# A change to a kernel

A Trainium2 kernel in raw Bass. Each change is traced through the code before it is run; then its result is given, and at the end why.

## The inputs

From the reference program:

~~~python
kernel_name = 'mk_gnn_ffn_d2_gnn_r32_5ab20e'
~~~

The reference program's inputs, by name, type and shape:

~~~text
x: float32 [3125, 256]
src: int32 [50000]
dst: int32 [50000]
edge_attr_5: float32 [50000, 5]
edge_weight: float32 [50000]
node_type_19: int32 [3125]
L0_gnn_eps: float32 [1]
L0_gnn_w1: float32 [256, 256]
L0_gnn_b1: float32 [256]
L0_gnn_w2: float32 [256, 256]
L0_gnn_b2: float32 [256]
L0_ffn_gate_w: float32 [256, 8]
L0_ffn_gate_b: float32 [8]
L0_ffn_w1: float32 [8, 256, 1024]
L0_ffn_b1: float32 [8, 1024]
L0_ffn_w2: float32 [8, 1024, 256]
L0_ffn_b2: float32 [8, 256]
L1_gnn_Wk: float32 [19, 256, 192]
L1_gnn_bk: float32 [19, 192]
L1_gnn_Wq: float32 [19, 256, 192]
L1_gnn_bq: float32 [19, 192]
L1_gnn_Wv: float32 [19, 256, 192]
L1_gnn_bv: float32 [19, 192]
L1_gnn_Wa: float32 [19, 512, 256]
L1_gnn_ba: float32 [19, 256]
L1_gnn_gamma: float32 [19, 256]
L1_gnn_beta: float32 [19, 256]
L1_gnn_w_time: float32 [32]
L1_gnn_b_time: float32 [32]
L1_ffn_W_fx: float32 [256, 512]
L1_ffn_b_fx: float32 [512]
L1_ffn_W_x: float32 [256, 512]
L1_ffn_b_x: float32 [512]
L1_ffn_W_slice: float32 [64, 64]
L1_ffn_b_slice: float32 [64]
L1_ffn_W_q: float32 [64, 64]
L1_ffn_W_k: float32 [64, 64]
L1_ffn_W_v: float32 [64, 64]
L1_ffn_W_out: float32 [512, 256]
L1_ffn_b_out: float32 [256]
L1_ffn_temperature: float32 [1, 8, 1, 1]
~~~

## The kernel

This version passes the check below. Parts that the changes do not touch are left out, as marked.

~~~python
from contextlib import ExitStack
import concourse.bass as bass
from concourse import mybir
ALU = mybir.AluOpType
ACT = mybir.ActivationFunctionType
AX = mybir.AxisListType
F32 = mybir.dt.float32
BF16 = mybir.dt.bfloat16
I32 = mybir.dt.int32
U32 = mybir.dt.uint32
ds = bass.ds
P = 128
N, D = 3125, 256
NT = 26
TAIL = N - 24 * P
E = 50000
EP, EC = 125, 400
W = 25
NB = 416
U = 4
SL = 4
NG = NB // U
REC = 128
R_EQ, R_META = 64, 96
CC = 10
# ... lines 26 to 32 stand in the diff
EX, F = 8, 1024
CAP = 489
CAPP = 512
H2, G = 8, 64
LN_EPS = 1e-5
BIG = 2.0 ** 100
TWO_PI = 6.283185307179586
MAGIC = 12582912.0
FAR = float(1 << 20)
def build(nc, A, out):
    ctx = ExitStack()
    with ctx:
        ctx.enter_context(nc.allow_non_contiguous_dma(reason="small tables of biases and types"))
        sems = {}
        def sem(name):
            if name not in sems:
                sems[name] = ctx.enter_context(nc.semaphore(name))
            return sems[name]
        def sb(name, shape, dt=F32):
            return ctx.enter_context(nc.sbuf_tensor(name, shape, dt))
        def dram(name, rows, cols):
            return nc.dram_tensor(name, (rows, cols), F32).ap()
# ... lines 55 to 61 stand in the diff
        typ_agg = dram("typ_agg", TT * P, D)
        typ_kvq = dram("typ_kvq", TT * P, KV + DK)
        typ_y = dram("typ_y", TT * P, D)
        X = sb("X", [P, NT, D])
        XN = sb("XN", [P, NT, D])
        BIGR = sb("BIGR", [P, NT * (SROW + D)])
        ACC = BIGR[:, 0:NT * SROW].rearrange("p (t c) -> p t c", c=SROW)
        AGG = BIGR[:, NT * SROW:].rearrange("p (t c) -> p t c", c=D)
        AR = sb("AR", [P, 15600])
        QS = sb("QS", [P, NT, DK])
        M = sb("M", [P, NT, H1])
        META = [sb("META0", [P, NB, 4]), sb("META1", [P, NB, 4])]
        ident = sb("ident", [P, P])
        identb = sb("identb", [P, P], BF16)
        tri = sb("tri", [P, P])
        ones = sb("ones", [P, P])
        iota1 = sb("iota1", [P, P])
        iotaz = sb("iotaz", [P, P])
        pcol = sb("pcol", [P, 1])
        valid = sb("valid", [P, NT])
        win = [sb("win0", [1, NB], I32), sb("win1", [1, NB], I32)]
        slot_e = [sb("slot_e0", [P, EC], I32), sb("slot_e1", [P, EC], I32)]
        mv = sb("mv", [P, NT, 2])
        rs = sb("rs", [P, 4, NT])
        bst = sb("bst", [P, 2, 6])
        slot_m = sb("slot_m", [P, NT], I32)
        rowof_m = sb("rowof_m", [P, NT], I32)
        gate_p = sb("gate_p", [P, NT])
        slot_t = sb("slot_t", [P, NT], I32)
        rowof_t = sb("rowof_t", [P, NT], I32)
        ttype = sb("ttype", [1, TT], I32)
        def ar(off, *shape, dt=F32):
            n = 1
            for k in shape:
                n *= k
            v = AR[:, off:off + n]
            if dt is not F32:
                v = AR[:, off:off + (n // 2 if dt is BF16 else n)].bitcast(dt)
            if len(shape) == 2:
                v = v.rearrange("p (a b) -> p a b", b=shape[1])
            if len(shape) == 3:
                v = v.rearrange("p (a b c) -> p a b c", b=shape[1], c=shape[2])
            return v
        PS = [ctx.enter_context(nc.psum_tensor(f"ps{k}", [P, 512], F32)) for k in range(8)]
        ids = [ar(0, EC, dt=I32), ar(400, EC, dt=I32)]
        wgt = ar(800, EC)
        lo1 = [ar(1200, EC), ar(1600, EC)]
        attr = ar(2000, EC, 5)
        logt = ar(4000, EC * 3)
        SCAN = ar(5200, W, EC)
        MASK = BIGR[:, 0:W * EC].rearrange("p (a b) -> p a b", b=EC)
        hi_i = ar(15200, EC, dt=I32)
        rk = sb("rk", [P, 5, 32])
        rk_i = sb("rk_i", [P, 32], I32)
        tmpf = BIGR[:, 10400:10816]
        jrow = BIGR[0:1, 12000:12416]
        wt_row = sb("wt_row", [P, 2, TD])
        Z0, Z1 = ar(5200, CC * 3, TD), ar(6160, CC * 3, TD)
        RD = [[ar(7200 + 2560 * s + 1280 * o, CC, REC) for o in range(2)] for s in range(2)]
        scst = [[sb(f"scst{s}{o}", [P, CC], I32) for o in range(2)] for s in range(2)]
        def loads_of(eng, ap_row, maxv, etype):
            _, vals = nc.values_load_multi_w_load_instructions(
                ap_row, engines=[etype], min_val=0, max_val=maxv,
                skip_runtime_bounds_check_because="clamped when the table was computed")
            return vals
        ET = mybir.EngineType
        block = ctx.enter_context(nc.Block())
        def bc(ap, shape):
            return ap.to_broadcast(shape)
        def ln_vector(ve, tag):
            for t in range(NT):
# ... lines 133 to 157 left out
        def consts_pool(pool):
# ... lines 159 to 161 left out
            pool.iota(iota1[:, :], [[1, P]], base=1, channel_multiplier=0, allow_small_or_imprecise_dtypes=True)
            pool.iota(iotaz[:, :], [[1, P]], base=0, channel_multiplier=0, allow_small_or_imprecise_dtypes=True)
            pool.iota(pcol[:, :], [[0, 1]], base=0, channel_multiplier=1, allow_small_or_imprecise_dtypes=True)
            pool.iota(jrow, [[1, NB]], base=0, channel_multiplier=0, allow_small_or_imprecise_dtypes=True)
# ... lines 166 to 171 left out
            pool.tensor_copy(identb[:, :], ident[:, :]).then_inc(sem("consts"), 1)
# ... lines 173 to 175 left out
        def loads_sync(sp):
# ... lines 177 to 183 left out
            for k, name in enumerate(("L1_gnn_w_time", "L1_gnn_b_time")):
                sp.dma_start(wt_row[:, k, :], A[name].rearrange("(a n) -> a n", a=1).to_broadcast([P, TD])).then_inc(sem("edges_in"), 16)
            sp.wait_ge(sem("zeros"), 1)
            for tab, rows, cols in ((rec_tab[0], NB * P, REC), (rec_tab[1], NB * P, REC), (moe_in, EX * CAPP, D),
                                    (typ_x, TT * P, D), (typ_agg, TT * P, D)):
                v = zero_view(tab, rows, cols)
                sp.dma_start(v, ZR.unsqueeze(1).to_broadcast([P, v.shape[1], 1024])).then_inc(sem("zeroed"), 16)
# ... lines 191 to 193 left out
        def rank_vector(ve, o):
# ... lines 195 to 199 left out
            ve.tensor_tensor(MASK[0:EP], tmpf[0:EP, 0:EC].unsqueeze(1).to_broadcast([EP, W, EC]),
                             iotaz[0:EP, 0:W].unsqueeze(2).to_broadcast([EP, W, EC]), ALU.is_equal)
# ... lines 202 to 228 left out
            for half in range(2):
                js = slice(208 * half, 208 * half + 208)
                ve.drain()
                ve.tensor_tensor(cmp, rk[0:1, 2, 0:W].unsqueeze(1).to_broadcast([1, 208, W]),
                                 jrow[:, js].unsqueeze(2).to_broadcast([1, 208, W]), ALU.is_le)
# ... lines 234 to 236 left out
            ve.tensor_scalar(win[o][:, :], tmpf[0:1, 0:NB], float(W - 1), None, ALU.min).then_inc(sem("win"), 1)
# ... lines 238 to 248 left out
        def embed_vector(ve):
# ... lines 250 to 256 left out
            def body(i, first):
                for s in range(2):
# ... lines 259 to 264 left out
                    ve.tensor_tensor(Z0[0:EP], logt[0:EP, ds(c * 3 * CC, 3 * CC)].unsqueeze(2).to_broadcast([EP, 3 * CC, TD]),
                                     wt_row[0:EP, 0, :].unsqueeze(1).to_broadcast([EP, 3 * CC, TD]), ALU.mult)
                    ve.drain()
                    ve.tensor_tensor(Z0[0:EP], Z0[0:EP], wt_row[0:EP, 1, :].unsqueeze(1).to_broadcast([EP, 3 * CC, TD]), ALU.add)
# ... lines 269 to 283 left out
        def embed_scalar(act):
            act.wait_ge(sem("edges_in"), 64)
            act.activation(logt[0:EP].rearrange("p (j k) -> p j k", k=3), attr[0:EP, :, 0:3], ACT.Ln, bias=1.0).then_inc(sem("logt"), 1)
            def body(i, first):
                for s in range(2):
                    act.wait_ge(sem("z_ready"), 2 * i + s + 1)
                    z = Z0.rearrange("p (j k) n -> p j k n", k=3)
                    for o, order in enumerate(((1, 0, 2), (2, 0, 1))):
                        for q, k in enumerate(order):
                            ins = act.activation(RD[s][o][0:EP, :, q * TD:(q + 1) * TD], z[0:EP, :, k, :], ACT.Sin)
                    ins.then_inc(sem("sin_done"), 1)
            run(act, NCH, body)
        def scatter_pool(pool):
            pool.wait_ge(sem("win"), 2)
            pool.wait_ge(sem("zeroed"), 16 * 5)
            def body(i, first):
                for s in range(2):
# ... lines 301 to 308 left out
                    pool.nop(nofuse=True)
                    for o in range(2):
                        for k in range(CC):
                            pool.indirect_dma_start(
                                rec_tab[o], bass.IndirectOffsetOnAxis(ap=scst[s][o][:, k:k + 1].bitcast(U32), axis=0),
                                RD[s][o][:, k, :], None, bounds_check=NB * P - 1, oob_is_err=False,
                            ).then_inc(sem(f"rd_sent{s}"), 16)
            run(pool, NCH, body)
        def meta_sync(sp):
            for s in range(2):
                sp.wait_ge(sem(f"rd_sent{s}"), 16 * 2 * CC * NCH)
            for o in range(2):
                v = rec_tab[o].rearrange("(b p) c -> p b c", p=P)
                for q in range(4):
                    bs = slice(104 * q, 104 * q + 104)
                    sp.dma_start(META[o][:, bs, :], v[:, bs, R_META:R_META + 4]).then_inc(sem(f"meta{o}"), 16)
        def pipe(eng, stages):
            lead = max(ahead for ahead, _ in stages)
            def step(i, s):
                for ahead, f in stages:
                    q = s + ahead
                    f(i + q // SL, q % SL)
            def edge(k):
                for ahead, f in stages:
                    if 0 <= k + ahead < NG:
                        f((k + ahead) // SL, (k + ahead) % SL)
            for k in range(-lead, SL):
                edge(k)
            last = (NG - lead) // SL
            with eng.Fori(1, last) as i:
                for s in range(SL):
                    step(i, s)
            for k in range(last * SL, NG):
                edge(k)
        def later(i, least=1):
            return not (isinstance(i, int) and i < least)
        GA = [ar(7200 + 1024 * s, U, D) for s in range(SL)]
        OW = [ar(11296 + 512 * s, U, P) for s in range(SL)]
        MST = [sb(f"mst{s}", [P, U, 4]) for s in range(SL)]
# ... lines 348 to 350 left out
        def l0_pool(pool):
            pool.wait_ge(sem("meta0"), 64)
            pool.wait_ge(sem("xn_tab"), 16)
            def gather(i, s):
                g = SL * i + s
                if later(i):
                    pool.wait_ge(sem("l0_mm"), g - SL + 1)
                pool.tensor_copy(IST[s][:, :], META[0][:, ds(g * U, U), 0].bitcast(I32)).then_inc(sem("ist"), 1)
                pool.wait_ge(sem("ist"), g + 1)
                pool.nop(nofuse=True)
# ... lines 361 to 364 left out
            pipe(pool, [(0, gather)])
        def l0_vector(ve):
# ... lines 367 to 370 left out
            def weights(i, s):
                g = SL * i + s
                if later(i):
                    ve.wait_ge(sem("l0_mm"), g - SL + 1)
                ve.tensor_copy(MST[s][:, :, :], META[0][:, ds(g * U, U), :])
                ve.drain()
                for u in range(U):
                    ins = ve.tensor_scalar(OW[s][:, u, :], iota1[:, :], MST[s][:, u, 1:2], MST[s][:, u, 2:3],
                                           ALU.is_equal, ALU.mult)
# ... lines 380 to 390 left out
            pipe(ve, [(2, weights), (0, add)])
        def l0_tensor(pe):
            def mm(i, s):
# ... lines 394 to 396 left out
                if later(i):
# ... lines 398 to 401 left out
            pipe(pe, [(0, mm)])
# ... lines 403 to 408 left out
        def mlp_sync(sp):
# ... lines 410 to 415 left out
            sp.dma_start(epsc, A["L0_gnn_eps"].rearrange("(a n) -> a n", a=1).to_broadcast([P, 1])).then_inc(sem("mlp_w"), 16)
# ... lines 417 to 458 left out
        def mlp_scalar(act):
            act.wait_ge(sem("mlp_w"), 80)
            def body(i, first):
                for s in range(2):
                    act.wait_ge(sem("mlp_ht"), 2 * i + s + 1)
                    act.activation(HTS[s].rearrange("p k n -> p (k n)"), PS[s][:, 0:D], ACT.Copy).then_inc(sem("mlp_hts"), 1)
                for s in range(2):
                    act.wait_ge(sem("mlp_z"), 2 * i + s + 1)
                    for f in range(2):
                        act.activation(ZTS[s][:, f, :], PS[2 + s][:, f * P:(f + 1) * P], ACT.Relu,
                                       bias=b1c[:, f:f + 1]).then_inc(sem("mlp_zs"), 1)
            run(act, NH, body)
        def place_tensor(pe, tag, OH, n):
            pe.wait_ge(sem(f"oh_{tag}"), 1)
            pe.matmul(PS[0][:, 0:NT * n], tri[:, :], OH, start=True, stop=True)
            pe.matmul(PS[1][:, 0:NT * n], ones[:, :], OH, start=True, stop=True).then_inc(sem(f"cnt_{tag}"), 1)
        def place_vector(ve, tag, OH, n, TOT, INC, EXC):
# ... lines 476 to 526 left out
        def route_scalar(act):
            act.wait_ge(sem("b1T"), 1)
            act.activation(b1T, PS[7][:, 0:64], ACT.Copy).then_inc(sem("b1T_sb"), 1)
            for t in range(NT):
# ... lines 531 to 533 left out
                act.activation(XTG[t % 2].rearrange("p k n -> p (k n)"), PS[t % 2][:, 0:D], ACT.Copy).then_inc(sem("xtg"), 1)
            act.wait_ge(sem("gate_sub"), 1)
            act.activation(T8a, T8a, ACT.Exp).then_inc(sem("gate_exp"), 1)
        def route_vector(ve):
            e_row = iotaz[:, 0:EX].unsqueeze(1).to_broadcast([P, NT, EX])
# ... lines 539 to 546 left out
            ve.tensor_tensor(T8a, LG, R26[:, 0, :].unsqueeze(2).to_broadcast([P, NT, EX]), ALU.subtract).then_inc(sem("gate_sub"), 1)
            ve.tensor_tensor(T8b, LG, R26[:, 0, :].unsqueeze(2).to_broadcast([P, NT, EX]), ALU.is_equal)
# ... lines 549 to 556 left out
            ve.tensor_tensor(OHm, e_row, R26[:, 1, :].unsqueeze(2).to_broadcast([P, NT, EX]), ALU.is_equal)
            ve.drain()
            ve.tensor_tensor(OHm, OHm, valid[:, :].unsqueeze(2).to_broadcast([P, NT, EX]), ALU.mult).then_inc(sem("oh_m"), 1)
# ... lines 560 to 589 left out
        def experts_sync(sp):
# ... lines 591 to 595 left out
            def body(i, first):
                for s in range(2):
                    e = 2 * i + s
                    if not first:
                        sp.wait_ge(sem("ex_y"), 4 * (2 * i + s - 1))
                        sp.nop(nofuse=True)
# ... lines 602 to 604 left out
                for s in range(2):
                    e = 2 * i + s
                    sp.wait_ge(sem("ex_ys"), 4 * (e + 1))
                    sp.nop(nofuse=True)
# ... lines 609 to 637 left out
        def experts_scalar(act):
            act.wait_ge(sem("b1T_sb"), 1)
            def body(i, first):
                for s in range(2):
                    e = 2 * i + s
                    act.activation(b1s[s][:, :], b1T[:, ds(8 * e, 8)], ACT.Copy)
# ... lines 644 to 646 left out
                    act.activation(XET[:, 0, :], PS[0][:, :], ACT.Copy).then_inc(sem("ex_xts"), 1)
                    act.drain()
                    for f in range(8):
# ... lines 650 to 652 left out
                        act.activation(HM[:, f, :], PS[2 + f % 2][:, :], ACT.Relu, bias=b1s[s][:, f:f + 1]).then_inc(sem("ex_hs"), 1)
# ... lines 654 to 677 left out
        def expert_rows_vector(ve):
# ... lines 679 to 686 left out
            for q, (op, lim) in enumerate(((ALU.is_gt, 3.4028234663852886e38), (ALU.is_lt, -3.4028234663852886e38))):
                ve.tensor_scalar(OFF, y, lim, None, op)
                ve.drain()
                ve.copy_predicated(y, OFF, TENK[:, q:q + 1].to_broadcast([P, NT * D]))
# ... lines 691 to 693 left out
            ve.copy_predicated(y, OFF, valid[:, 25:26].to_broadcast([P, NT * D]))
# ... lines 695 to 712 left out
        def types_vector(ve):
            t_row = iotaz[:, 0:T1]
# ... lines 715 to 718 left out
            ve.tensor_tensor(OHt, t_row.unsqueeze(1).to_broadcast([P, NT, T1]), NTF.unsqueeze(2).to_broadcast([P, NT, T1]), ALU.is_equal)
            ve.drain()
            ve.tensor_tensor(OHt, OHt, valid[:, :].unsqueeze(2).to_broadcast([P, NT, T1]), ALU.mult).then_inc(sem("oh_t"), 1)
# ... lines 722 to 734 left out
            ve.tensor_tensor(EXCt, EXCt, TB[:, 2, :].unsqueeze(1).to_broadcast([P, NT, T1]), ALU.add)
# ... lines 736 to 743 left out
            ve.tensor_tensor(TCM[0:1], TB[0:1, 1, :].unsqueeze(1).to_broadcast([1, TT, T1]),
                             iotaz[0:1, 0:TT].unsqueeze(2).to_broadcast([1, TT, T1]), ALU.is_le)
# ... lines 746 to 760 left out
        TW = [ar(1152 * s, 2, 3 * PROJ) for s in range(2)]
        TBR = [ar(2304 + 576 * s, 3 * PROJ) for s in range(2)]
        TX = [ar(3456 + 256 * s, D) for s in range(2)]
        TXT = [ar(3968 + 256 * s, 2, P) for s in range(2)]
        TROW = [ar(4480 + 440 * s, KV + DK) for s in range(2)]
        def kvq_sync(sp):
            sp.wait_ge(sem("typ_x"), 16 * 25)
            sp.wait_ge(sem("x2"), 1)
            ws = [A["L1_gnn_W" + c].rearrange("t (k p) n -> p (t k) n", p=P) for c in "kvq"]
            bs = [A["L1_gnn_b" + c] for c in "kvq"]
            xin = typ_x.rearrange("(b p) d -> b p d", p=P)
            def body(i, first):
                for s in range(2):
                    it = 2 * i + s
                    ty = loads_of(sp, ttype[0:1, ds(it, 1)], T1 - 1, ET.SP)[0]
                    if not first:
                        sp.wait_ge(sem("kvq_mm"), 2 * i + s - 1)
                        sp.nop(nofuse=True)
                    for c in range(3):
                        sp.dma_start(TW[s][:, :, c * PROJ:(c + 1) * PROJ], ws[c][:, ds(ty * 2, 2), :]).then_inc(sem(f"kvq_in{s}"), 16)
                        sp.dma_start(TBR[s][0:1, c * PROJ:(c + 1) * PROJ], bs[c][ds(ty, 1), :]).then_inc(sem(f"kvq_in{s}"), 16)
                    sp.dma_start(TX[s], xin[ds(it, 1), :, :].rearrange("b p d -> (b p) d")).then_inc(sem(f"kvq_in{s}"), 16)
            run(sp, NTY2, body)
        def kvq_tensor(pe):
            def body(i, first):
                for s in range(2):
                    pe.wait_ge(sem(f"kvq_in{s}"), 112 * (i + 1))
                    if not first:
                        pe.wait_ge(sem("kvq_xt"), 2 * i + s - 1)
                    for k in range(2):
                        ins = pe.transpose(PS[s][:, k * P:(k + 1) * P], TX[s][:, k * P:(k + 1) * P], ident[:, :])
                    ins.then_inc(sem("kvq_tp"), 1)
                for s in range(2):
                    pe.wait_ge(sem("kvq_xt"), 2 * i + s + 1)
                    if not first:
                        pe.wait_ge(sem("kvq_row"), 2 * (2 * i + s - 1))
                    kv, q = PS[2 + s][:, 0:KV], PS[4 + s]
                    for k in range(2):
                        pe.matmul(kv, TXT[s][:, k, :], TW[s][:, k, 0:KV], start=(k == 0), stop=False)
                    pe.matmul(kv, ones[0:1, :], TBR[s][0:1, 0:KV], start=False, stop=True)
                    for h in range(4):
                        wd = DK if h < 3 else PROJ - 3 * DK
                        c0 = KV + h * DK
                        for k in range(2):
                            pe.matmul(q[:, 0:wd], TXT[s][:, k, :], TW[s][:, k, c0:c0 + wd], start=(h == 0 and k == 0), stop=False,
                                      skip_group_check=True)
                        ins = pe.matmul(q[:, 0:wd], ones[0:1, :], TBR[s][0:1, c0:c0 + wd], start=False, stop=(h == 3),
                                        skip_group_check=True)
                    ins.then_inc(sem("kvq_mm"), 1)
            run(pe, NTY2, body)
        def kvq_scalar(act):
            rows = typ_kvq.rearrange("(b p) d -> b p d", p=P)
            def body(i, first):
                for s in range(2):
                    act.wait_ge(sem("kvq_tp"), 2 * i + s + 1)
                    if not first:
                        act.wait_ge(sem("kvq_mm"), 2 * i + s - 1)
                    act.activation(TXT[s].rearrange("p k n -> p (k n)"), PS[s][:, 0:D], ACT.Copy).then_inc(sem("kvq_xt"), 1)
                for s in range(2):
                    it = 2 * i + s
                    act.wait_ge(sem("kvq_mm"), 2 * i + s + 1)
                    if not first:
                        act.wait_ge(sem(f"kvq_out{s}"), 16 * i)
                    act.activation(TROW[s][:, 0:KV], PS[2 + s][:, 0:KV], ACT.Copy).then_inc(sem("kvq_row"), 1)
                    act.activation(TROW[s][:, KV:], PS[4 + s][:, 0:DK], ACT.Copy).then_inc(sem("kvq_row"), 1)
                    act.wait_ge(sem("kvq_row"), 2 * (2 * i + s + 1))
                    act.dma_start(rows[ds(it, 1), :, :].rearrange("b p d -> (b p) d"), TROW[s]).then_inc(sem(f"kvq_out{s}"), 16)
            run(act, NTY2, body)
        KVG = BIGR[:, 0:NT * (KV + DK)].rearrange("p (t d) -> p t d", d=KV + DK)
        def kvq_rows_pool(pool):
            for s in range(2):
                pool.wait_ge(sem(f"kvq_out{s}"), 16 * NTY2)
            for t in range(NT):
                pool.indirect_dma_start(KVG[:, t, :], None, typ_kvq,
                                        bass.IndirectOffsetOnAxis(ap=rowof_t[:, t:t + 1].bitcast(U32), axis=0)
# ... lines 836 to 842 stand in the diff
            ve.drain()
# ... lines 844 to 856 stand in the diff
            vt = v_tab[o].rearrange("(b p) c -> p b c", p=P)
            if o:
                sp.wait_ge(sem("sum"), NG)
                sp.nop(nofuse=True)
            def load(i, s):
                g = o * NG + SL * i + s
                if later(i):
                    sp.wait_ge(sem("prod"), g - SL + 1)
                    sp.nop(nofuse=True)
                    sp.wait_ge(sem(f"v_out{s}"), 16 * (o * (NG // SL) + i))
                    sp.nop(nofuse=True)
                sp.dma_start(KVR[s][:, :, KV:ROW], rec[:, ds((SL * i + s) * U, U), 0:3 * TD]).then_inc(sem(f"edges{s}"), 16)
# ... lines 869 to 881 stand in the diff
                g = o * NG + SL * i + s
                if later(i):
                    pool.wait_ge(sem("prod"), g - SL + 1)
                    pool.wait_ge(sem(f"v_out{s}"), 16 * (o * (NG // SL) + i))
                pool.tensor_copy(IST[s][:, :], META[o][:, ds((SL * i + s) * U, U), 0].bitcast(I32)).then_inc(sem("ist"), 1)
                pool.wait_ge(sem("ist"), NG + g + 1)
                pool.nop(nofuse=True)
                for u in range(U):
                    pool.indirect_dma_start(KVR[s][:, u, 0:KV], None, kv_tab,
# ... lines 891 to 922 stand in the diff
                ve.tensor_reduce(ATS[s % 2], PRD.rearrange("p u (h d) -> p (u h) d", d=DK), AX.X, ALU.add).then_inc(sem("att"), 1)
            def maxima(i, s):
                g = o * NG + SL * i + s
                b = (SL * i + s) * U
                ws = loads_of(ve, win[o][0:1, ds(b, U)], W - 1, ET.DVE)
                ve.tensor_copy(ATT[:, ds(b, U), :].rearrange("p u h -> p (u h)"), ATS[s % 2])
                bm = BM[s % 2]
                for u in range(U):
                    ve.wait_ge(sem("bm"), U * g + u + 1)
                    ve.tensor_reduce(bm[:, u * H1:(u + 1) * H1], PS[4 + u][:, :].rearrange("p (h e) -> p h e", e=P),
                                     AX.X, ALU.max).then_inc(sem("bmr"), 1)
                for u in range(U):
# ... lines 935 to 941 stand in the diff
            for u in range(U):
                ins = pe.transpose(PS[s % 2][:, u * P:(u + 1) * P], OH[s][:, u, :], ident[:, :])
            return ins
        def score_tensor(pe, o):
            def turn(i, s):
                g = o * NG + SL * i + s
                pe.wait_ge(sem("oh"), g + 1)
                if later(i) or s >= 2:
                    pe.wait_ge(sem("ot"), 2 * (g - 1))
                transposes(pe, s).then_inc(sem("ohT"), 1)
            def queries(i, s):
# ... lines 953 to 959 stand in the diff
                    q = PS[2 + s % 2][:, u * 64:u * 64 + DK]
                    pe.matmul(q, OT[s % 2][:, u, :], QS[:, ds(ws[u], 1), :].rearrange("p t d -> p (t d)"), start=True, stop=False,
                              skip_group_check=True)
                    ins = pe.matmul(PS[2 + s % 2][:, u * 64 + DK - TD:u * 64 + DK], ident[:, :], KVR[s][:, u, KV + 2 * TD:ROW],
                                    start=False, stop=True, skip_group_check=True)
                ins.then_inc(sem("q"), 1)
            def spread(i, s):
                g = o * NG + SL * i + s
                pe.wait_ge(sem("att"), g + 1)
# ... lines 969 to 1009 stand in the diff
                if later(i) or s >= 2:
                    ve.wait_ge(sem("exp"), g - 1)
                ve.tensor_tensor(ARG[s % 2], ATT[:, ds((SL * i + s) * U, U), :].rearrange("p u h -> p (u h)"),
                                 PS[2 + s % 2][:, 0:U * H1], ALU.subtract).then_inc(sem("arg"), 1)
            def weigh(i, s):
                ve.wait_ge(sem("exp"), o * NG + SL * i + s + 1)
                for u in range(U):
                    v = VB[s][:, u, 0:H1 * DK].rearrange("p (h d) -> p h d", d=DK)
                    ins = ve.tensor_tensor(v, v, VB[s][:, u, D:SROW].unsqueeze(2).to_broadcast([P, H1, DK]), ALU.mult)
                ins.then_inc(sem("pv"), 1)
            def add(i, s):
                ws = loads_of(ve, win[o][0:1, ds((SL * i + s) * U, U)], W - 1, ET.DVE)
                ve.wait_ge(sem("sum"), o * NG + SL * i + s + 1)
                for u in range(U):
# ... lines 1024 to 1030 stand in the diff
            ve.drain()
            for h in range(H1):
                a = ACC[:, :, h * DK:(h + 1) * DK]
                ve.tensor_tensor(a, a, RCP[:, :, h].unsqueeze(2).to_broadcast([P, NT, DK]), ALU.mult)
            ve.drain()
            if o == 0:
                ve.tensor_copy(AGG, ACC[:, :, 0:D])
            else:
                ve.tensor_tensor(AGG, AGG, ACC[:, :, 0:D], ALU.add).then_inc(sem("agg"), 1)
            ve.drain()
        def sum_tensor(pe, o):
            pe.wait_ge(sem("max"), o + 1)
            def turn(i, s):
                g = o * NG + SL * i + s
                pe.wait_ge(sem("oh2"), g + 1)
                if later(i) or s >= 2:
                    pe.wait_ge(sem("ot2"), g - 1)
                transposes(pe, s).then_inc(sem("oh2T"), 1)
            def lookup(i, s):
                g = o * NG + SL * i + s
                ws = loads_of(pe, win[o][0:1, ds((SL * i + s) * U, U)], W - 1, ET.PE)
                pe.wait_ge(sem("ot2"), g + 1)
                if later(i) or s >= 2:
                    pe.wait_ge(sem("arg"), g - 1)
                for u in range(U):
                    ins = pe.matmul(PS[2 + s % 2][:, u * H1:(u + 1) * H1], OT[s % 2][:, u, :],
                                    M[:, ds(ws[u], 1), :].rearrange("p t h -> p (t h)"), start=True, stop=True,
                                    skip_group_check=True)
                ins.then_inc(sem("m"), 1)
            def sums(i, s):
                g = o * NG + SL * i + s
                pe.wait_ge(sem("pv"), g + 1)
                for u in range(U):
                    if later(i) or s:
# ... lines 1065 to 1072 stand in the diff
                if later(i) or s >= 2:
                    act.wait_ge(sem("m"), g - 1)
                act.activation(OT[s % 2].rearrange("p u n -> p (u n)"), PS[s % 2][:, :], ACT.Copy).then_inc(sem("ot2"), 1)
# ... lines 1076 to 1085 stand in the diff
        AT2 = [ar(4096 + 256 * s, 2, P) for s in range(2)]
        ROWS3 = [ar(4608 + 768 * s, 3 * D) for s in range(2)]
        YT = [ar(6144 + 256 * s, D) for s in range(2)]
        YST = [sb(f"yst{s}", [P, 6]) for s in range(2)]
        YMV = [sb(f"ymv{s}", [P, 2]) for s in range(2)]
        YRS = [sb(f"yrs{s}", [P, 4, 1]) for s in range(2)]
        def agg_pool(pool):
            pool.wait_ge(sem("agg"), 1)
            for t in range(25):
                pool.indirect_dma_start(typ_agg, bass.IndirectOffsetOnAxis(ap=slot_t[:, t:t + 1].bitcast(U32), axis=0),
                                        AGG[:, t, :], None, bounds_check=TT * P - 1, oob_is_err=False
                                        ).then_inc(sem("typ_agg"), 16)
        def proj_sync(sp):
            sp.wait_ge(sem("typ_agg"), 16 * 25)
            wa = A["L1_gnn_Wa"].rearrange("t (k p) n -> p (t k) n", p=P)
            ain = typ_agg.rearrange("(b p) d -> b p d", p=P)
            xin = typ_x.rearrange("(b p) d -> b p d", p=P)
            yout = typ_y.rearrange("(b p) d -> b p d", p=P)
            def body(i, first):
                for s in range(2):
                    it = 2 * i + s
                    ty = loads_of(sp, ttype[0:1, ds(it, 1)], T1 - 1, ET.SP)[0]
                    if not first:
                        sp.wait_ge(sem(f"pj_out{s}"), 16 * i)
                        sp.nop(nofuse=True)
                    sp.dma_start(WA[s], wa[:, ds(ty * 4, 4), :]).then_inc(sem(f"pj_in{s}"), 16)
                    for c, name in enumerate(("L1_gnn_ba", "L1_gnn_gamma", "L1_gnn_beta")):
                        sp.dma_start(ROWS3[s][0:1, c * D:(c + 1) * D], A[name][ds(ty, 1), :]).then_inc(sem(f"pj_in{s}"), 16)
                    for c, src in enumerate((ain, xin)):
                        sp.dma_start(AX2[s][:, c, :], src[ds(it, 1), :, :].rearrange("b p d -> (b p) d")).then_inc(sem(f"pj_in{s}"), 16)
                for s in range(2):
                    it = 2 * i + s
                    sp.wait_ge(sem("pj_y"), 2 * i + s + 1)
                    sp.nop(nofuse=True)
                    sp.dma_start(yout[ds(it, 1), :, :].rearrange("b p d -> (b p) d"), YT[s]).then_inc(sem(f"pj_out{s}"), 16)
            run(sp, NTY2, body)
        def proj_tensor(pe):
            def body(i, first):
                for s in range(2):
                    pe.wait_ge(sem(f"pj_in{s}"), 96 * (i + 1))
                    if not first:
                        pe.wait_ge(sem("pj_y"), 2 * i + s - 1)
                    for k in range(2):
                        ins = pe.transpose(PS[s][:, k * P:(k + 1) * P], AX2[s][:, 0, k * P:(k + 1) * P], ident[:, :])
                    ins.then_inc(sem("pj_t"), 1)
                    pe.matmul(PS[4 + s][:, :], ones[0:1, :], ROWS3[s][0:1, D:3 * D], start=True, stop=True).then_inc(sem("pj_gb"), 1)
                for s in range(2):
                    pe.wait_ge(sem("pj_ts"), 2 * i + s + 1)
                    pe.wait_ge(sem("pj_ws"), 2 * i + s + 1)
                    y = PS[2 + s][:, 0:D]
                    for k in range(2):
                        pe.matmul(y, AT2[s][:, k, :], WS[s][:, k, :], start=(k == 0), stop=False)
                    pe.matmul(y, ones[0:1, :], ROWS3[s][0:1, 0:D], start=False, stop=True).then_inc(sem("pj_mm"), 1)
            run(pe, NTY2, body)
        def proj_scalar(act):
            def body(i, first):
                for s in range(2):
                    act.wait_ge(sem("pj_t"), 2 * i + s + 1)
                    if not first:
                        act.wait_ge(sem("pj_mm"), 2 * i + s - 1)
                    act.activation(AT2[s].rearrange("p k n -> p (k n)"), PS[s][:, 0:D], ACT.Copy).then_inc(sem("pj_ts"), 1)
                for s in range(2):
                    act.wait_ge(sem("pj_v"), 2 * i + s + 1)
                    act.activation(YRS[s][:, 1, :], YRS[s][:, 0, :], ACT.Sqrt).then_inc(sem("pj_sd"), 1)
            run(act, NTY2, body)
        def proj_vector(ve):
            def body(i, first):
                for s in range(2):
                    ve.wait_ge(sem(f"pj_in{s}"), 96 * (i + 1))
                    if not first:
                        ve.wait_ge(sem("pj_mm"), 2 * i + s - 1)
# ... lines 1157 to 1219 left out
        def slice_sync(sp):
# ... lines 1221 to 1235 left out
            ld(TMP[:, 0, :], A["L1_ffn_temperature"].rearrange("a h b c -> (a b c) h").to_broadcast([P, H2]))
        N_SL = 16 * 17
        def slice_prep_vector(ve):
# ... lines 1239 to 1251 left out
            tmp = TMP[:, 1, :].unsqueeze(2).to_broadcast([P, H2, G])
# ... lines 1253 to 1316 left out
        def slices_scalar(act):
            for t in range(NT):
# ... lines 1319 to 1322 left out
                act.activation(XT4[s].rearrange("p k n -> p (k n)"), PS[0][:, 0:D], ACT.Copy).then_inc(sem("x4ts"), 1)
# ... lines 1324 to 1326 left out
                act.activation(FX[s][:, :, 0:G], PS[2 + 2 * s][:, :].rearrange("p (h c) -> p h c", c=G), ACT.Copy).then_inc(sem("fxs"), 1)
# ... lines 1328 to 1332 left out
        def slice_turned(act, t):
            act.wait_ge(sem("sl_mm"), t + 1)
            act.activation(SWT[:, t, :, :].rearrange("p h n -> p (h n)"), PS[1][:, :], ACT.Copy).then_inc(sem("sw_t2"), 1)
        def slices_vector(ve):
            for t in range(NT):
# ... lines 1338 to 1344 left out
                ve.tensor_tensor(SW[s], lg, SM[s][:, 0, :].unsqueeze(2).to_broadcast([P, H2, G]), ALU.subtract).then_inc(sem("lgs"), 1)
# ... lines 1346 to 1354 left out
                ve.tensor_tensor(SW[s], SW[s], SM[s][:, 2, :].unsqueeze(2).to_broadcast([P, H2, G]), ALU.mult).then_inc(sem("sw"), 1)
        def tokens_vector(ve):
            ve.wait_ge(sem("sl_mm"), NT)
            for h in range(HP):
# ... lines 1359 to 1379 left out
                ve.tensor_scalar(PP, BDM, BIG, -BIG, ALU.mult, ALU.add)
# ... lines 1381 to 1561 left out
~~~

## The check

Each version is built for the chip and then run in the instruction-level simulator with its race detector on. The run must end, and the outputs must be finite and agree with the reference within bounds. A version can fail by a data race, a semaphore race, a deadlock, NaN or inf, wrong values, a read of memory that it has not written, or a refusal by the build. The simulator fills memory that was never written with NaN and refuses most reads of bytes that still belong to an earlier tile. The race detector takes semaphore waits and drains, with what follows from them, as order. Queue order serves between TensorE's matmuls and transposes, except in the row-tile case below; on another engine it does not order a compute instruction's write after an earlier compute instruction's read, whatever the distance. It also counts as data races, when nothing orders them, two engines on one PSUM bank and 32-partition quadrant, reads included; two matmuls from different row tiles of one tiling mode into one bank and quadrant; and two Pool instructions in which different Q7 cores both read or both write the same 16 partitions, the cores being counted from each operand's start partition. A wait on an engine's compute instruction covers its earlier compute instructions. Most reads of SBUF or PSUM bytes last written under another tensor's name are refused, padding included.

## Change 1, to the kernel above

~~~diff
--- before.py
+++ after.py
@@ -26,7 +26,6 @@
 PROJ, TD, H1, DK = 192, 32, 4, 56
 KV = 2 * PROJ
 ROW = KV + 3 * TD
-VROW = PROJ + 2 * TD
 SROW = D + H1
 T1 = 19
 TT = 44
@@ -55,7 +54,7 @@
         xn_tab = dram("xn_tab", NT * P, D)
         kv_tab = dram("kv_tab", NT * P, KV)
         rec_tab = [dram("rec_dst", NB * P, REC), dram("rec_src", NB * P, REC)]
-        v_tab = [dram("v_dst", NB * P, VROW), dram("v_src", NB * P, VROW)]
+        v_tab = [dram("v_dst", NB * P, PROJ), dram("v_src", NB * P, PROJ)]
         moe_in = dram("moe_in", EX * CAPP, D)
         moe_out = dram("moe_out", EX * CAPP, D)
         typ_x = dram("typ_x", TT * P, D)
@@ -836,7 +835,10 @@
                                         ).then_inc(sem("kvg"), 16)
         def kvq_rows_sync(sp):
             sp.wait_ge(sem("kvg"), 16 * NT)
-            sp.dma_start(kv_tab.rearrange("(t p) d -> p t d", p=P), KVG[:, :, 0:KV]).then_inc(sem("kv_tab"), 16)
+            kv = kv_tab.rearrange("(t p) d -> p t d", p=P)
+            for half in range(2):
+                sp.dma_start(kv[:, :, (1 - half) * PROJ:(2 - half) * PROJ], KVG[:, :, half * PROJ:(half + 1) * PROJ]
+                             ).then_inc(sem("kv_tab"), 16)
         def kvq_rows_vector(ve):
             ve.wait_ge(sem("kvg"), 16 * NT)
             ve.tensor_copy(QS[:, :, :], KVG[:, :, KV:])
@@ -844,13 +846,15 @@
         KVR = [ar(U * ROW * s, U, ROW) for s in range(SL)]
         OH = [ar(7680 + 512 * s, U, P) for s in range(SL)]
         OT = [ar(9728 + 512 * s, U, P) for s in range(2)]
-        NEG = [ar(10752 + 256 * s, U, P, dt=BF16) for s in range(2)]
-        PRD = ar(11264, U, H1 * DK)
-        ATS = [ar(12160 + 16 * s, U * H1) for s in range(2)]
-        BM = [ar(12192 + 16 * s, U * H1) for s in range(2)]
-        ARG = [ar(12224 + 16 * s, U * H1) for s in range(2)]
-        RCP = ar(12260, NT, H1)
-        ATT = ar(12400, NB, H1)
+        NEG = [ar(14092 + 256 * s, U, P, dt=BF16) for s in range(SL)]
+        LO = [ar(10752 + 16 * s, U) for s in range(SL)]
+        DIST = ar(10816, U, P)
+        PRD = ar(11330, U, H1 * DK)
+        ATS = [ar(12226 + 16 * s, U * H1) for s in range(2)]
+        BM = [ar(12258 + 16 * s, U * H1) for s in range(2)]
+        ARG = [ar(12290 + 16 * s, U * H1) for s in range(2)]
+        RCP = ar(12322, NT, H1)
+        ATT = ar(12428, NB, H1)
         VB = [ar(U * SROW * s, U, SROW) for s in range(SL)]
         def score_sync(sp, o):
             rec = rec_tab[o].rearrange("(b p) c -> p b c", p=P)
@@ -869,13 +873,11 @@
             def store(i, s):
                 sp.wait_ge(sem(f"rows{s}"), ROWS0 + 64 * (o * (NG // SL) + i + 1))
                 sp.nop(nofuse=True)
-                sp.wait_ge(sem(f"edges{s}"), 16 * (2 * o * (NG // SL) + i + 1))
-                sp.nop(nofuse=True)
-                sp.dma_start(vt[:, ds((SL * i + s) * U, U), :], KVR[s][:, :, PROJ:PROJ + VROW]).then_inc(sem(f"v_out{s}"), 16)
+                sp.dma_start(vt[:, ds((SL * i + s) * U, U), :], KVR[s][:, :, 0:PROJ]).then_inc(sem(f"v_out{s}"), 16)
             pipe(sp, [(0, store), (3, load)])
         ROWS0 = 64 * (NG // SL)
         def score_pool(pool, o):
-            pool.wait_ge(sem("kv_tab"), 16)
+            pool.wait_ge(sem("kv_tab"), 32)
             if o:
                 pool.wait_ge(sem("sum"), NG)
             def gather(i, s):
@@ -891,32 +893,29 @@
                                             bass.IndirectOffsetOnAxis(ap=IST[s][:, u:u + 1].bitcast(U32), axis=0)
                                             ).then_inc(sem(f"rows{s}"), 16)
             pipe(pool, [(0, gather)])
-        def onehots(ve, o, i, s, done):
-            ve.tensor_copy(MST[s][:, :, :], META[o][:, ds((SL * i + s) * U, U), :])
-            ve.drain()
+        def onehots(act, o, i, s, done):
+            act.activation(LO[s], META[o][:, ds((SL * i + s) * U, U), 1], ACT.Copy)
+            act.drain()
             for u in range(U):
-                ins = ve.tensor_scalar(OH[s][:, u, :], iota1[:, :], MST[s][:, u, 1:2], None, ALU.is_equal)
-            ins.then_inc(sem(done), 1)
+                act.activation(DIST[:, u, :], iota1[:, :], ACT.Abs, scale=-1.0, bias=LO[s][:, u:u + 1])
+            act.drain()
+            act.activation(OH[s].rearrange("p u n -> p (u n)"), DIST.rearrange("p u n -> p (u n)"), ACT.Relu,
+                           scale=-1.0, bias=1.0).then_inc(sem(done), 1)
         def score_vector(ve, o):
-            ve.wait_ge(sem("kv_tab"), 16)
+            ve.wait_ge(sem("kv_tab"), 32)
             ve.memset(BIGR[:, 0:NT * SROW], 0.0)
             ve.memset(M[:, :, :], -1.0e30)
             ve.drain()
-            def onehot(i, s):
-                if later(i):
-                    ve.wait_ge(sem("ohT"), o * NG + SL * i + s - SL + 1)
-                onehots(ve, o, i, s, "oh")
             def products(i, s):
                 g = o * NG + SL * i + s
                 b = (SL * i + s) * U
                 ve.wait_ge(sem("q"), g + 1)
                 ve.wait_ge(sem(f"rows{s}"), ROWS0 + 64 * (o * (NG // SL) + i + 1))
-                ve.wait_ge(sem(f"edges{s}"), 16 * (2 * o * (NG // SL) + i + 1))
+                ve.wait_ge(sem(f"edges{s}"), 16 * (3 * o * (NG // SL) + i + 1))
                 q = PS[2 + s % 2][:, 0:U * 64].rearrange("p (u c) -> p u c", c=64)
-                for h in range(3):
-                    ve.tensor_tensor(PRD[:, :, h * DK:(h + 1) * DK], KVR[s][:, :, h * DK:(h + 1) * DK], q[:, :, 0:DK], ALU.mult)
-                ve.tensor_tensor(PRD[:, :, 3 * DK:PROJ], KVR[s][:, :, 3 * DK:PROJ], q[:, :, 0:PROJ - 3 * DK], ALU.mult)
-                ve.tensor_tensor(PRD[:, :, PROJ:], KVR[s][:, :, KV:KV + TD], q[:, :, DK - TD:DK], ALU.mult).then_inc(sem("prod"), 1)
+                ve.tensor_tensor(PRD.rearrange("p u (h d) -> p u h d", d=DK),
+                                 KVR[s][:, :, PROJ:KV + TD].rearrange("p u (h d) -> p u h d", d=DK),
+                                 q[:, :, 0:DK].unsqueeze(2).to_broadcast([P, U, H1, DK]), ALU.mult).then_inc(sem("prod"), 1)
                 ve.drain()
                 if later(i) or s >= 2:
                     ve.wait_ge(sem("bm"), U * (g - 1))
@@ -935,7 +934,7 @@
                     ve.drain()
                     m = M[:, ds(ws[u], 1), :].rearrange("p t h -> p (t h)")
                     ve.tensor_tensor(m, m, bm[:, u * H1:(u + 1) * H1], ALU.max)
-            pipe(ve, [(1, products), (0, maxima), (4, onehot)])
+            pipe(ve, [(1, products), (0, maxima)])
             ve.drain()
             ve.tensor_copy(RCP[:, 0, :], iotaz[:, 0:H1]).then_inc(sem("max"), 1)
         def transposes(pe, s):
@@ -953,7 +952,7 @@
                 g = o * NG + SL * i + s
                 ws = loads_of(pe, win[o][0:1, ds((SL * i + s) * U, U)], W - 1, ET.PE)
                 pe.wait_ge(sem("ot"), 2 * (g + 1))
-                pe.wait_ge(sem(f"edges{s}"), 16 * (2 * o * (NG // SL) + i + 1))
+                pe.wait_ge(sem(f"edges{s}"), 16 * (3 * o * (NG // SL) + i + 1))
                 if later(i) or s >= 2:
                     pe.wait_ge(sem("prod"), g - 1)
                 for u in range(U):
@@ -969,41 +968,43 @@
                 for u in range(U):
                     if later(i) or s:
                         pe.wait_ge(sem("bmr"), U * g + u - U + 1)
-                    pe.matmul(PS[4 + u][:, :], identb[:, :], NEG[s % 2][:, u, :].unsqueeze(1).to_broadcast([P, H1, P]),
+                    pe.matmul(PS[4 + u][:, :], identb[:, :], NEG[s][:, u, :].unsqueeze(1).to_broadcast([P, H1, P]),
                               start=True, stop=False, skip_group_check=True)
                     for h in range(H1):
                         ins = pe.matmul(PS[4 + u][:, h * P:(h + 1) * P], ATS[s % 2][:, u * H1 + h:u * H1 + h + 1].to_broadcast([P, P]),
                                         ident[:, :], start=False, stop=(h == 3), skip_group_check=True)
                     ins.then_inc(sem("bm"), 1)
-            pipe(pe, [(2, turn), (1, queries), (0, spread)])
+            pipe(pe, [(2, queries), (3, turn), (0, spread)])
         def score_scalar(act, o):
+            def onehot(i, s):
+                if later(i):
+                    act.wait_ge(sem("ohT"), o * NG + SL * i + s - SL + 1)
+                onehots(act, o, i, s, "oh")
             def copies(i, s):
                 g = o * NG + SL * i + s
                 act.wait_ge(sem("ohT"), g + 1)
                 if later(i) or s >= 2:
                     act.wait_ge(sem("q"), g - 1)
                 act.activation(OT[s % 2].rearrange("p u n -> p (u n)"), PS[s % 2][:, :], ACT.Copy).then_inc(sem("ot"), 1)
-                if later(i) or s >= 2:
-                    act.wait_ge(sem("bm"), U * (g - 1))
-                act.activation(NEG[s % 2].rearrange("p u n -> p (u n)"), PS[s % 2][:, :], ACT.Copy, scale=BIG, bias=-BIG).then_inc(sem("ot"), 1)
-            pipe(act, [(0, copies)])
+                if later(i):
+                    act.wait_ge(sem("bm"), U * (g - SL + 1))
+                act.activation(NEG[s].rearrange("p u n -> p (u n)"), PS[s % 2][:, :], ACT.Copy, scale=BIG, bias=-BIG).then_inc(sem("ot"), 1)
+            pipe(act, [(0, copies), (1, onehot)])
         def sum_sync(sp, o):
             for s in range(SL):
                 sp.wait_ge(sem(f"v_out{s}"), 16 * (NG // SL) * (o + 1))
             sp.wait_ge(sem("prod"), NG * (o + 1))
             sp.nop(nofuse=True)
+            rec = rec_tab[o].rearrange("(b p) c -> p b c", p=P)
             vt = v_tab[o].rearrange("(b p) c -> p b c", p=P)
             def load(i, s):
                 if later(i):
                     sp.wait_ge(sem("sum"), o * NG + SL * i + s - SL + 1)
                     sp.nop(nofuse=True)
-                sp.dma_start(VB[s][:, :, 0:VROW], vt[:, ds((SL * i + s) * U, U), :]).then_inc(sem(f"edges{s}"), 16)
+                sp.dma_start(VB[s][:, :, 0:PROJ], vt[:, ds((SL * i + s) * U, U), :]).then_inc(sem(f"edges{s}"), 16)
+                sp.dma_start(VB[s][:, :, PROJ:D], rec[:, ds((SL * i + s) * U, U), 0:2 * TD]).then_inc(sem(f"edges{s}"), 16)
             pipe(sp, [(0, load)])
         def sum_vector(ve, o):
-            def onehot(i, s):
-                if later(i):
-                    ve.wait_ge(sem("sum"), o * NG + SL * i + s - SL + 1)
-                onehots(ve, o, i, s, "oh2")
             def argument(i, s):
                 g = o * NG + SL * i + s
                 ve.wait_ge(sem("m"), g + 1)
@@ -1024,7 +1025,7 @@
                     a = ACC[:, ds(ws[u], 1), :].rearrange("p t d -> p (t d)")
                     ve.tensor_tensor(a, a, PS[4 + u][:, 0:SROW], ALU.add).then_inc(sem("add"), 1)
                     ve.drain()
-            pipe(ve, [(0, add), (1, weigh), (2, argument), (3, onehot)])
+            pipe(ve, [(1, weigh), (2, argument), (0, add)])
             ve.tensor_scalar(RCP, ACC[:, :, D:SROW], 1.0e-16, None, ALU.add)
             ve.drain()
             ve.reciprocal(RCP, RCP)
@@ -1065,8 +1066,12 @@
                         pe.wait_ge(sem("add"), U * g + u - U + 1)
                     ins = pe.matmul(PS[4 + u][:, 0:SROW], OH[s][:, u, :], VB[s][:, u, :], start=True, stop=True)
                 ins.then_inc(sem("sum"), 1)
-            pipe(pe, [(0, sums), (2, lookup), (3, turn)])
+            pipe(pe, [(3, turn), (0, sums), (3, lookup)])
         def sum_scalar(act, o):
+            def onehot(i, s):
+                if later(i):
+                    act.wait_ge(sem("sum"), o * NG + SL * i + s - SL + 1)
+                onehots(act, o, i, s, "oh2")
             def copies(i, s):
                 g = o * NG + SL * i + s
                 act.wait_ge(sem("oh2T"), g + 1)
@@ -1076,10 +1081,10 @@
             def exponentials(i, s):
                 g = o * NG + SL * i + s
                 act.wait_ge(sem("arg"), g + 1)
-                act.wait_ge(sem(f"edges{s}"), 16 * ((2 * o + 1) * (NG // SL) + i + 1))
+                act.wait_ge(sem(f"edges{s}"), 16 * ((3 * o + 1) * (NG // SL) + 2 * (i + 1)))
                 act.activation(VB[s][:, :, D:SROW], ARG[s % 2].rearrange("p (u h) -> p u h", h=H1), ACT.Exp,
                                scale=float(DK) ** -0.5).then_inc(sem("exp"), 1)
-            pipe(act, [(0, exponentials), (1, copies)])
+            pipe(act, [(1, copies), (0, exponentials), (2, onehot)])
         WA = [ar(1024 * s, 4, D) for s in range(2)]
         WS = [ar(2048 + 512 * s, 2, D) for s in range(2)]
         AX2 = [ar(3072 + 512 * s, 2, D) for s in range(2)]
~~~

### Trace

1. The hunks in order.
- VROW goes; `v_tab` narrows to PROJ = 192 columns.
- `kvq_rows_sync` issues two DMAs that swap halves; `kv_tab` semaphore reaches 32.
- AR layout: NEG gets 4 slots at 14092; LO and DIST are new; PRD, ATS, BM, ARG, RCP, ATT move.
- Store sends `KVR[s][:, :, 0:PROJ]` and drops its edges wait.
- `onehots` moves from VectorE to ScalarE, using LO and DIST.
- `products` becomes one multiply; the vector pipe loses `onehot`.
- Edges counts go from 2 to 3 per o. The PE pipe becomes queries 2, turn 3, spread 0; NEG is indexed by s.
- Sum: a second load from rec, onehots on ScalarE, reordered pipes.

2. AR space. KVR ends at 4·1920 = 7680, OH at 9728, OT at 10752. LO ends at 10816 and DIST at 11328. PRD is 11330 + 896 = 12226, ATS ends at 12258, BM at 12290, ARG at 12322. RCP is 12322 + 104 = 12426; ATT is 12428 + 1664 = 14092; NEG ends at 15116. All are below 15600 and disjoint.

3. Are the values the same? `(1 - half) * PROJ` puts k at 192:384 and v at 0:192. KVR from 192 to 416 is then k plus rec 0:32, which is 224 = 4·56. The old code multiplied head 3 as 24 columns by q[0:24] and 32 by q[24:56], so every head uses q[0:56], as the broadcast does. Old `KVR[PROJ:PROJ+VROW]` was v plus rec 0:64; VB now gets v and `rec[..., 0:2 * TD]`. Equal. The operands have a partition and three free dims, which fits the three 3-D patterns the Trainium skill gives for tensor_tensor. Only q is in PSUM.

4. The one-hot arithmetic: relu(1 − |lo − iota|) is 1 at equality and 0 for other integers. Equal to the old form.

5. Edges counts. Each slot sees 26 loads in score and 52 in sum, so 78 per o. The waits `3 * o * 26 + i + 1` and `(3 * o + 1) * 26 + 2 * (i + 1)` match. Could a later load fill the count early? The next sum load waits for `sum` of the slot's earlier group, which follows its exp. It cannot.

6. Store without its edges wait: it reads only 0:192, written by the gathers, for which it waits on `rows`. The edge load writes 384:480. No overlap.

7. ScalarE buffers. Does DIST get overwritten while Relu still reads it? The next call runs the LO copy and `act.drain()` before Abs, which covers the Relu. OH[s] in score waits on ohT of g−4. At o=1, onehot(0,0) has no wait because i=0; OH[0] was last read by sums(100). The last exp waited for arg 104, and VectorE's argument(103) comes after add(100), which waited for sum ≥ 101. Covered. onehot(0,1) follows copies(0,0), whose ohT ≥ 105 comes after all of PE's sums. Covered. ScalarE's first use of this AR range after the kvq phase depends partly on left-out users of that range; nothing printed contradicts it.

8. Does score deadlock? PE runs turn0; queries0, turn1; queries1, turn2; queries2 (prod ≥ 1), turn3, spread0. ScalarE runs onehot0; copies0, onehot1; copies1, onehot2; copies2 (q ≥ 1), onehot3. products(0) needs q ≥ 1, besides its `rows` and `edges`, and no bm. products(2) needs bm ≥ 4 from spread0, which nothing later blocks. In a middle trip, copies(g) needs bm of g−4 and PE's queries(g) runs after spread(g−3). It moves on.

9. Sum order. PE's turn(k+3) needs onehot(k+3), at ScalarE step k+1 after exp(k+1), whose argument(k+1) is at VectorE step k−1. onehot(k+3) needs sums(k−1). lookup(k+3) needs copies(k+3), and the turn is already issued. There is no cycle.

10. The removed VectorE block held `ve.drain()` inside `onehots`. Which accesses did that drain separate? `products` now is: waits, `tensor_tensor(PRD ...)` with prod, `ve.drain()`, an optional bm wait, then `tensor_reduce(ATS[s % 2], PRD ...)` with att. No drain follows the reduce. The pipe is `[(1, products), (0, maxima)]`, with lead 1. Edge −1 runs products(0) alone. Edge 0 runs products(1) and then maxima(0). The old pipe ran onehot(3) after products(0), and its drain stood between the two.

11. Now reduce(0) reads PRD and the next VectorE data instruction, the multiply of products(1), writes the whole of PRD. Does any wait of products(1) imply that reduce(0) ended? `q` ≥ 2 comes from queries(1), at PE edge −1. PE waits on att only in spread(0), at edge 0. queries(1) has s=1 and i=0, so not even a prod wait, and prod is raised by the multiply, before the reduce. It also needs ot ≥ 4 from ScalarE copies(1), which waits on ohT only. `rows1` comes from Pool gather(0,1) and `edges1` from SP load(0,1), and in trip 0 neither waits for anything after reduce(0). Nothing orders the pair.

12. Is queue order enough? The check says that outside TensorE it does not order a write after an earlier read. The drain inside products(1) comes after its multiply, too late. In later trips maxima(k−1) lies between products(k) and products(k+1), and holds a `ve.drain()` before the M update, so only the first pair is open, once for each o.

13. The other VectorE reuses: ATS of group g was last read by maxima(g−2), with drains since; BM likewise. In sum, add ends in a drain. NEG[s] waits for bm ≥ 4(g−3), which is spread(g−4). These hold.

14. Weighing. Layout, counts, values and progress all close. The fault met is the write after read on PRD between products(0) and products(1) in score at o=0, present on every schedule because no semaphore or drain joins them. The values would probably still be right in the run, so the failure expected is the race detector's report of a data race.

Verdict before the run: it fails with a data race (chance of passing: 12 in 100).

### Result

The version failed with a data race.

~~~text
RaceCondition: Single-core race (core 0)
READ(QS) without proper synchronization with prior op WRITE(QS) which is DVE instruction #2000, but this READ is only synchronized with DVE instructions through #1999.
Prior Instruction I-10910 : DVE TensorCopy wait:S[kvg]>=416 out=[dt.float32@QS_set:[[1456, 128], [1, 1456]]] in=[dt.float32@BIGR_set+384:[[13416, 128], [440, 26], [1, 56]]] 
Current Instruction I-4879 :  PE Matmult out=[dt.float32@ps2_set:[[512, 128], [1, 56]]] in=[dt.float32@QS_set:R[PE_tmp_4877][[1456, 128], [1, 56]], dt.float32@AR_set+9728:[[15600, 128], [1, 128]]] start_tensor_calc=True stop_tensor_calc=False tile_size=(128, 128) tile_position=(0, 0) 
~~~

## Trying a fix

The message names `QS`: the VectorE `tensor_copy` in `kvq_rows_vector` (I-10910, DVE instruction #2000) writes it, and the first matmul of `queries` (I-4879) reads it, ordered only after #1999. Before the change `turn` waited on `oh` from VectorE, whose one-hot followed that copy. With `onehots` on ScalarE, `oh`, `ohT` and `ot` come from ScalarE and TensorE alone, and queries(0) does not wait for `prod`. The repair must join the copy to TensorE. A new semaphore would exceed the kernel's supply, so the copy raises `max` first, `score_tensor` waits for 1 and `sum_tensor` for `o + 2`. The move also took a drain out of the VectorE queue: steps 10 and 11 show the multiply of products(1) overwriting `PRD` unordered after reduce(0). A drain before the multiply mends that.

~~~diff
--- before.py
+++ after.py
@@ -842,5 +842,5 @@
         def kvq_rows_vector(ve):
             ve.wait_ge(sem("kvg"), 16 * NT)
-            ve.tensor_copy(QS[:, :, :], KVG[:, :, KV:])
+            ve.tensor_copy(QS[:, :, :], KVG[:, :, KV:]).then_inc(sem("max"), 1)
             ve.drain()
         KVR = [ar(U * ROW * s, U, ROW) for s in range(SL)]
@@ -914,4 +914,5 @@
                 ve.wait_ge(sem(f"edges{s}"), 16 * (3 * o * (NG // SL) + i + 1))
                 q = PS[2 + s % 2][:, 0:U * 64].rearrange("p (u c) -> p u c", c=64)
+                ve.drain()
                 ve.tensor_tensor(PRD.rearrange("p u (h d) -> p u h d", d=DK),
                                  KVR[s][:, :, PROJ:KV + TD].rearrange("p u (h d) -> p u h d", d=DK),
@@ -943,4 +944,5 @@
             return ins
         def score_tensor(pe, o):
+            pe.wait_ge(sem("max"), 1)
             def turn(i, s):
                 g = o * NG + SL * i + s
@@ -1041,5 +1043,5 @@
             ve.drain()
         def sum_tensor(pe, o):
-            pe.wait_ge(sem("max"), o + 1)
+            pe.wait_ge(sem("max"), o + 2)
             def turn(i, s):
                 g = o * NG + SL * i + s
~~~

`max` now stands at 1 after the copy and at `o + 2` after each score phase, so `sum_tensor` still waits for its own maxima. The later raises depend on `bm` from TensorE and so follow the wait for 1; no cycle arises. The drain puts every read of `PRD` before the next multiply. No semaphore or space is added. The remaining risks are a left-out wait on `max` and another order that VectorE's `oh` used to carry, above all for ScalarE's first writes to `OH`, `LO` and `DIST`. Chance of passing: 77 in 100.

The patched version passed the check.

The run confirms that no race is left with the `max` wait and the `PRD` drain together; it tests neither alone, and the patched version was not run on a chip. The patch cures the `QS` race. It orders a little more than the faults need: `turn` is held behind the copy too, and the drain runs in every trip where only the first pair per `o` needs it. No printed line bears out the try's claim that a new semaphore would exceed the kernel's supply.

## Why change 1 failed

The deciding rule is from the Trainium skill: engines run in parallel and are ordered only by semaphores. In the kernel before the change, `oh` protected the table: a wait on an engine's compute instruction covers its earlier compute instructions. With `oh` raised by ScalarE, the matmul could on a chip read `QS` before it is written; whether timing would hide this is not run. For `PRD` the rule is the check's: outside TensorE, queue order does not order a write after an earlier read.

The trace in hindsight. The forecast of a data race was right, but by a wrong cause: steps 10 to 12 follow `PRD` on VectorE, while the message names `QS` between VectorE and TensorE. Step 10 asked only what the removed `ve.drain()` separated, not what the moved `oh` increment carried across engines; no step looks at `QS`.

Step 14 is false in "The fault met is the write after read on PRD": the pair met is VectorE's write of `QS` and TensorE's read of it.

The `PRD` doubt has no message of its own. The printed code supports it, and the patched version closes it with a drain ahead of the multiply; that drain alone is not run. Step 7 rested partly on left-out lines.

To carry over. When work that raises a semaphore moves to another engine, list everything the old engine wrote or read before that increment. For each access on another engine that relied on it, a read after a write or a write after either, find a wait, direct or through other engines, that still reaches the old engine's access. Here the first read of the table `QS` was ordered only through `oh`.
